# A change to a kernel

A Trainium2 kernel in raw Bass. Each change is traced through the code before it is run; then its result is given, and at the end why.

## The inputs

From the reference program:

~~~python
kernel_name = 'mk_prb_d1_jaxref_r4_1b7da6'
~~~

The reference program's inputs, by name, type and shape:

~~~text
L0_attn_hidden_states: float32 [1, 2048, 1024]
L0_attn_in_proj_w: float32 [10304, 1024]
L0_attn_conv_weight: float32 [6144, 4]
L0_attn_conv_bias: float32 [6144]
L0_attn_dt_bias: float32 [64]
L0_attn_A_log: float32 [64]
L0_attn_D: float32 [64]
L0_attn_norm_weight: float32 [4096]
L0_attn_out_proj_w: float32 [1024, 4096]
L0_ffn_W_base: float32 [1024, 1024]
L0_ffn_b_base: float32 [1024]
L0_ffn_W_router: float32 [8, 1024]
L0_ffn_A: float32 [8, 16, 1024]
L0_ffn_B: float32 [8, 1024, 16]
~~~

## The kernel

This version passes the check below. Parts that the changes do not touch are left out, as marked.

~~~python
import concourse.bass as bass
from concourse import mybir
from contextlib import ExitStack
F32 = mybir.dt.float32
F32R = mybir.dt.float32r
U32 = mybir.dt.uint32
ALU = mybir.AluOpType
ACT = mybir.ActivationFunctionType
L, DM, H, P, N, G = 2048, 1024, 64, 64, 128, 8
I = H * P
HPG = H // G
GC = I // G
TB = 512
NQ = L // TB
Q = 128
NC = TB // Q
KD = DM // 128
XT = GC // 128
NSET = XT + 2
KZ = GC // 128
OT = DM // 128
NE, RANK = 8, 16
EPS = 1e-5
LOG_ZERO = -104.0
NCONST = NSET * 4 + NSET + XT
BIAS0, NORM0 = 4 * NSET, 5 * NSET
PER_G = 14
SLOTS = 1 + NSET + 10 + 6 * PER_G + 17 + 4
K_DT, K_FIRST = 0, 1
K_X = 11
K_OUT = 7
K_TAIL = 20
def k_gate(g_is_0, j):
    return (7 if g_is_0 else 3) + j
NO_GROUP = -1
ACT_EV = 1 + NSET + G * XT + (G - 1) * NSET
DVE_EV = (G - 1) * OT + (1 + OT) + OT
PREPS = G + 1
S_STEPS = NC + 2
LN_STEPS = 4
CR_DENSE, CR_EVAC, CR_2, CR_Y = 4, 2, 2, 4
def layer_kernel(nc, x_tok, x_tr, w_slots, group_const, dt_bias, a_log, d_skip, b_base, lora_b, out_tr):
    ctx = ExitStack()
    with ctx:
        def sb(name, shape, dt=F32):
            return ctx.enter_context(nc.sbuf_tensor(name, shape, dt))
        def pb(name):
            return ctx.enter_context(nc.psum_tensor(name, [128, 512], F32))
        def sem(name):
            return ctx.enter_context(nc.semaphore(name))
        xn_hi = sb("xn_hi", [128, KD, TB], F32R)
        xn_lo = sb("xn_lo", [128, KD, TB], F32R)
        w_raw = [sb(f"w_raw{i}", [128, 1024]) for i in range(2)]
        w_hi = [sb(f"w_hi{i}", [128, 1024], F32R) for i in range(2)]
        w_lo = [sb(f"w_lo{i}", [128, 1024], F32R) for i in range(2)]
        xT = [sb(f"xT{i}", [128, XT, TB]) for i in range(2)]
        BC = [sb(f"BC{i}", [128, 2, TB]) for i in range(2)]
        BT, CT = ([bc[:, i, :] for bc in BC] for i in range(2))
# ... lines 59 to 75 left out
        E = sb("E", [128, HPG, Q])
# ... lines 77 to 95 left out
        x_next = [t[:].rearrange("p a b -> p (a b)") for t in (BC[0], conv_us)] * 2
# ... lines 97 to 120 left out
        def token_tiles(t):
            return [t[:, 2 * i:2 * i + 2, :].rearrange("p a b -> p (a b)") for i in range(t.shape[1] // 2)]
        xn_next = token_tiles(xT[0]) * 2
        x_first, xn_first = token_tiles(acc), token_tiles(xT[0]) + token_tiles(gate)
        cum_dram = nc.dram_tensor("cum_scratch", [NC, H, Q], F32).ap()
        bank = [pb("dense0"), pb("dense1")]
        pX, pCB, pD0, pU, pY, pS = pb("pX"), pb("pCB"), pb("pD0"), pb("pU"), pb("pY"), pb("pS")
        ln_banks = [pCB, pX, pU, pY]
        ln_banks_first = ln_banks + [pD0, pS] + bank
        const_loaded = sem("const_loaded")
        const_made = sem("const_made")
        zeroed = sem("zeroed")
        const_vec = sem("const_vec")
        const_act = sem("const_act")
        w_loaded = [sem("w_loaded0"), sem("w_loaded1")]
        hi_done = sem("hi_done")
        lo0_done = sem("lo0_done")
        lo1_done = sem("lo1_done")
        dense_done = sem("dense_done")
# ... lines 140 to 144 left out
        xn_done = sem("xn_done")
# ... lines 146 to 165 left out
        gate_done = sem("gate_done")
# ... lines 167 to 181 left out
        s2 = sem("s2")
# ... lines 183 to 187 left out
        s3 = sem("s3")
        z_done = sem("z_done")
        zhi_done = sem("zhi_done")
        def slot(q, g, k):
            return q * SLOTS + g * PER_G + k
        def dense_n(q, g, k, h):
            return q * (2 * SLOTS) + g * (2 * PER_G) + (2 * k + h + 1 + CR_DENSE)
        def act_n(q, g, j):
            return q * ACT_EV + g * (XT + NSET) + (1 + NSET + j + 1 + CR_EVAC)
# ... lines 197 to 200 left out
        def tail_n(q, i):
            return q * DVE_EV + (G * OT + 1 + i + 1 + CR_EVAC)
        def grp(q, g):
            return q * G + g
        def chunk(q, g, c):
            return q * (G * NC) + g * NC + c
        def post_n(q, g, j):
            return q * (G * NSET) + g * NSET + (j + 1)
        DT_ACT, DT_DVE, RT_DVE = 7, 19, 19
        block = ctx.enter_context(nc.Block())
        @block.sync
        def _(sp):
            def load_x(b, i, dst):
                sp.dma_start(dst[i], x_tok[bass.ds(b * TB + i * 128, 128), :]).then_inc(x_loaded[i], 16)
            load_x(0, 0, x_first)
            load_x(0, 1, x_first)
            sp.dma_start(w_raw[0][:], w_slots[0]).then_inc(w_loaded[0], 16)
            load_x(0, 2, x_first)
            load_x(0, 3, x_first)
            sp.dma_start(w_raw[1][:], w_slots[1]).then_inc(w_loaded[1], 16)
            for t, src in ((consts, group_const), (D_all, d_skip), (bb, b_base), (lora_sb, lora_b),
                           (dtb, dt_bias), (A_neg, a_log)):
                sp.dma_start(t[:], src).then_inc(const_loaded, 16)
            with sp.Fori(0, NQ) as q:
                def load_w(n, s):
                    sp.wait_ge(lo0_done, q * SLOTS + n - 1)
                    sp.wait_ge(lo1_done, q * SLOTS + n - 1)
                    sp.dma_start(w_raw[s][:], w_slots[n]).then_inc(w_loaded[s], 16)
                def load_pairs(first, end):
                    with sp.Fori(first, end) as pair:
                        for s in range(2):
                            sp.wait_ge(lo0_done, q * SLOTS + pair * 2 + (s - 1))
                            sp.wait_ge(lo1_done, q * SLOTS + pair * 2 + (s - 1))
                            sp.dma_start(w_raw[s][:], w_slots[bass.ds(pair * 2 + s, 1)].rearrange("o p f -> (o p) f"))\
                              .then_inc(w_loaded[s], 16)
                load_w(2, 0)
                load_w(3, 1)
                load_pairs(2, SLOTS // 2 - 7)
                sp.wait_ge(s2, chunk(q, 6, 3) * 2 + 2)
                sp.wait_ge(gate_done, grp(q, 7) * XT + XT)
                load_x(q + 1, 0, x_next)
                load_x(q + 1, 1, x_next)
                load_pairs(SLOTS // 2 - 7, SLOTS // 2 - 2)
                sp.wait_ge(xn_done, q * NC + (NC + 1 + CR_2))
                load_x(q + 1, 2, x_next)
                sp.wait_ge(xn_done, q * NC + (NC + 2 + CR_2))
                load_x(q + 1, 3, x_next)
                load_pairs(SLOTS // 2 - 2, SLOTS // 2 + 1)
            sp.wait_ge(out_stored, 16 + NQ * 64)
        @block.gpsimd
        def _(pool):
# ... lines 252 to 269 left out
            assert n_made == 15
            def lo_first_half(s, n):
                pool.wait_ge(hi_done, n)
                nc.gpsimd.tensor_tensor(w_lo[s][:, 0:512], w_raw[s][:, 0:512], w_hi[s][:, 0:512].bitcast(F32),
                                        ALU.subtract).then_inc(lo0_done, 1)
            def ln_inv(b, i):
                n = b * NC + i
                pool.wait_ge(ln_stat, n * LN_STEPS + LN_STEPS)
                nc.gpsimd.tensor_tensor(ln_r[:, i, 0:1], mv[:, i, 1:2], eps_t[:, 0:1], ALU.add).then_inc(ln_rstd, 1)
                pool.wait_ge(ln_rstd, n * 2 + 1)
                nc.gpsimd.tensor_tensor(ln_r[:, i, 1:2], ln_r[:, i, 0:1], eps_t[:, 1:2], ALU.pow).then_inc(ln_rstd, 1)
            ln_inv(0, 0)
            ln_inv(0, 1)
# ... lines 283 to 285 left out
            ln_inv(0, 3)
            for t in (halo, halo_out, S_all):
                nc.gpsimd.memset(t[:], 0.0).then_inc(zeroed, 1)
            def block_body(q):
                def lo(g, k):
                    lo_first_half(k % 2, q * (2 * SLOTS) + g * (2 * PER_G) + (2 * (k + 2) + 1))
                def lo_both(g, k):
                    lo(g, k)
                    pool.wait_ge(hi_done, q * (2 * SLOTS) + g * (2 * PER_G) + (2 * (k + 2) + 2))
                    nc.gpsimd.tensor_tensor(w_lo[k % 2][:, 512:1024], w_raw[k % 2][:, 512:1024],
                                            w_hi[k % 2][:, 512:1024].bitcast(F32), ALU.subtract).then_inc(lo1_done, 1)
                def chunk_pre(g, p, c):
                    n = chunk(q, g, c)
                    if c == 0:
                        pool.wait_ge(prep_done, q * PREPS + g + 2)
                    pool.wait_ge(y_step, n * 3 + CR_Y)
                    pool.wait_ge(ck_evac, n * 2 + 1)
                    nc.gpsimd.tensor_tensor(xD[:].rearrange("t (h p) -> t h p", h=HPG),
                                            x_ck[:].rearrange("t (h p) -> t h p", h=HPG),
                                            D_g[:].unsqueeze(2).broadcast_to([128, HPG, P]), ALU.mult)\
                        .then_inc(xd_done, 1)
                    pool.wait_ge(s_upd, grp(q, g) * S_STEPS + (c + 1 + 1))
                    nc.gpsimd.tensor_tensor(S_dec[:].rearrange("n (h p) -> n h p", h=HPG),
                                            S_cur[:].rearrange("n (h p) -> n h p", h=HPG),
                                            tok_g[:, 3 * NC + c, :].unsqueeze(2).broadcast_to([128, HPG, P]), ALU.mult)\
                        .then_inc(sdec_done, 1)
                    pool.wait_ge(cs_hi, n + 1)
                    for lo_part, raw, hi_part in ((C_lo, CT[p][:, c * Q:(c + 1) * Q], C_hi), (S_lo, S_cur[:], S_hi)):
                        ins = nc.gpsimd.tensor_tensor(lo_part[:], raw, hi_part[:].bitcast(F32), ALU.subtract)
                    ins.then_inc(cs_lo, 1)
                def wx_low(g, c):
                    pool.wait_ge(wx_hi_done, chunk(q, g, c) + 1)
                    nc.gpsimd.tensor_tensor(wx_lo[:], wx[:], wx_hi[:].bitcast(F32), ALU.subtract).then_inc(wx_lo_done, 1)
                def inv_rms(g, c):
                    n = chunk(q, g, c)
                    pool.wait_ge(sq_done, n + 1 + 1)
                    nc.gpsimd.tensor_tensor(rstd[:, 0:1], ssq[:], eps_t[:, 0:1], ALU.add).then_inc(rstd_done, 1)
                    pool.wait_ge(rstd_done, n * 2 + 1)
                    nc.gpsimd.tensor_tensor(rstd[:, 1:2], rstd[:, 0:1], eps_t[:, 1:2], ALU.pow).then_inc(rstd_done, 1)
                pool.wait_ge(lo1_done, q * SLOTS + 2)
                lo_both(0, K_DT)
                for j in range(NSET):
                    lo_both(0, K_FIRST + j)
                def group(g, p, first=False, last=False):
                    lo(g, k_gate(first, 0))
                    lo(g, k_gate(first, 1))
                    chunk_pre(g, p, 0)
                    lo(g, k_gate(first, 2))
                    wx_low(g, 0)
                    lo(g, k_gate(first, 3))
                    if not first:
                        lo(g, K_OUT)
                    inv_rms(g, 0)
                    chunk_pre(g, p, 1)
                    if first:
                        lo(g, K_X)
                        wx_low(g, 1)
                        lo(g, K_X + 1)
                    else:
                        lo(g, K_OUT + 1)
                        wx_low(g, 1)
                        lo(g, K_OUT + 2)
                        lo(g, K_OUT + 3)
                    inv_rms(g, 1)
                    chunk_pre(g, p, 2)
                    k = K_X + (2 if first else 0)
                    lo(g, k)
                    wx_low(g, 2)
                    k += 1
                    while k < K_X + (4 if first or last else 3):
                        lo(g, k)
                        k += 1
                    inv_rms(g, 2)
                    chunk_pre(g, p, 3)
                    if last:
                        ln_inv(q + 1, 0)
                        ln_inv(q + 1, 1)
                    lo(g, k)
                    wx_low(g, 3)
                    k += 1
                    while k < K_X + (7 if last else 6):
                        lo(g, k)
                        k += 1
                    inv_rms(g, 3)
                    if last:
                        lo(g, K_X + 7)
                        ln_inv(q + 1, 2)
                        ln_inv(q + 1, 3)
                        lo(g, K_X + 8)
                group(0, 0, first=True)
                with pool.Fori(0, 3) as pair:
                    group(pair * 2 + 1, 1)
                    group(pair * 2 + 2, 0)
                group(7, 1, last=True)
                for m in range(4):
                    lo(7, K_TAIL + m)
            with pool.Fori(0, NQ) as q:
                block_body(q)
        @block.scalar
        def _(act):
            act.sem_inc(evac_act, CR_EVAC)
            act.sem_inc(sq_done, 1)
            act.sem_inc(out_stored, 16)
            def split_hi(s, h):
                sl = slice(512 * h, 512 * h + 512)
                nc.scalar.activation(w_hi[s][:, sl], w_raw[s][:, sl], ACT.Copy).then_inc(hi_done, 1)
            def ln_high(b, i, banks=ln_banks):
                for h in range(2):
                    act.wait_ge(lnT_done, b * (2 * NC) + (2 * i + h + 1))
                    nc.scalar.activation(xn_hi[:, 4 * h:4 * h + 4, i * 128:(i + 1) * 128],
                                         banks[(2 * i + h) % len(banks)][:].rearrange("p (k t) -> p k t", k=4), ACT.Copy)\
                        .then_inc(xn_hi_done, 1)
            for i in range(NC):
                if i < 2:
                    act.wait_ge(w_loaded[i], 16)
                    split_hi(i, 0)
                    split_hi(i, 1)
                ln_high(0, i, ln_banks_first)
            act.wait_ge(const_loaded, 96)
            nc.scalar.activation(A_neg[:], A_neg[:], ACT.Exp).then_inc(const_act, 1)
            def block_body(q):
                n_dt = 0
                def dt_step(ins):
                    nonlocal n_dt
                    n_dt += 1
                    ins.then_inc(dt_act, 1)
                def dt_wait():
                    act.wait_ge(dt_act, q * DT_ACT + n_dt)
                def split(g, k):
                    s = k % 2
                    act.wait_ge(w_loaded[s], (q * (SLOTS // 2) + g * (PER_G // 2) + ((k + 2) // 2 + 1)) * 16)
                    for h in range(2):
                        act.wait_ge(dense_done, dense_n(q, g, k, h))
                        split_hi(s, h)
                def ev_conv(g, k, j, b):
                    r = j % 2
                    act.wait_ge(dense_done, dense_n(q, g if k >= K_X else 0, k, 1))
                    if j >= 2:
                        act.wait_ge(post, post_n(q, g + 1, j - 2))
                    elif k >= K_X:
                        act.wait_ge(gate_done, grp(q, g) * XT + (j + 2 + 1))
                    if j == 0:
                        act.wait_ge(prep_done, q * PREPS + g + 2)
# ... lines 429 to 527 left out
                def group(g, p, first=False, last=False):
                    def gate_unit(j):
                        split(g, k_gate(first, j))
                        ev_gate(g, first, j)
                    def x_unit(j):
                        split(g, K_X + j)
                        if not last:
                            if j >= 1:
                                tanh_conv(g, j - 1)
                            ev_conv(g, K_X + j, j, (K_X + j) % 2)
                    def out_unit(m):
                        if not first:
                            split(g, K_OUT + m)
                    gate_unit(0)
                    gate_unit(1)
                    chunk_1(g, p, 0, last)
                    split(g, k_gate(first, 2))
                    if not first:
                        z_high(g - 1, 3)
                    ev_gate(g, first, 2)
                    gate_unit(3)
                    out_unit(0)
                    if first:
                        router_exp()
                    mean_square(g, 0)
                    chunk_1(g, p, 1, last)
                    out_unit(1)
                    out_unit(2)
                    if first:
                        x_unit(0)
                        x_unit(1)
                    out_unit(3)
                    mean_square(g, 1)
                    if not first:
                        act.wait_ge(dense_done, dense_n(q, g, K_OUT + 3, 1))
                    z_high(g, 0)
                    if last:
                        router_copy()
                    chunk_1(g, p, 2, last)
                    x = [2, 4, 4, 6, 6] if first else [0, 3, 4, 6, 7] if last else [0, 2, 3, 5, 6]
                    for j in range(x[0], x[1]):
                        x_unit(j)
                    z_high(g, 1)
                    for j in range(x[1], x[2]):
                        x_unit(j)
                    mean_square(g, 2)
                    chunk_1(g, p, 3, last)
                    for j in range(x[2], x[3]):
                        x_unit(j)
                    z_high(g, 2)
                    for j in range(x[3], x[4]):
                        x_unit(j)
                    mean_square(g, 3)
                    if last:
                        x_unit(7)
                        z_high(7, 3)
                        x_unit(8)
                    else:
                        tanh_conv(g, 5)
# ... lines 587 to 591 left out
                def store(m):
                    act.wait_ge(evac_dve, tail_n(q, 2 * m + 1))
                    act.dma_start(out_tr[bass.ds(q, 1), :, 2 * m:2 * m + 2, :].rearrange("b p o t -> (b p) o t"),
                                  acc[:, 2 * m:2 * m + 2, :]).then_inc(out_stored, 16)
                ln_high(q + 1, 0)
                ln_high(q + 1, 1)
                split(7, K_TAIL)
                ln_high(q + 1, 2)
                split(7, K_TAIL + 1)
                store(0)
                ln_high(q + 1, 3)
                split(7, K_TAIL + 2)
                store(1)
                split(7, K_TAIL + 3)
                store(2)
                store(3)
            with act.Fori(0, NQ) as q:
                block_body(q)
        @block.tensor
        def _(pe):
            pe.sem_inc(dense_done, CR_DENSE)
            pe.wait_ge(const_made, 15)
            def ln_transpose(b, i, src=xn_next, banks=ln_banks):
                pe.wait_ge(xn_done, b * NC + (i + 1 + CR_2))
                for h in range(2):
                    if 2 * i + h >= len(banks):
                        pe.wait_ge(xn_lo_done, b * (2 * NC) + (2 * i + h - 4 + 1))
                    for t in range(4):
                        mm = nc.tensor.transpose(banks[(2 * i + h) % len(banks)][:, t * 128:(t + 1) * 128],
                                                 src[i][:, (4 * h + t) * 128:(4 * h + t + 1) * 128], ident[:])
                    mm.then_inc(lnT_done, 1)
            for i in range(NC):
                ln_transpose(0, i, xn_first, ln_banks_first)
            def block_body(q):
                def weights(g, k, h):
                    pe.wait_ge(lo0_done if h == 0 else lo1_done, slot(q, g, k) + 1)
                def w(k, t):
                    return (w_hi[k % 2][:, t * 128:(t + 1) * 128], w_lo[k % 2][:, t * 128:(t + 1) * 128])
                def three(out, lhs, rhs, start, stop):
                    nc.tensor.matmul(out, lhs[0], rhs[0], start=start, stop=False)
                    nc.tensor.matmul(out, lhs[0], rhs[1], start=False, stop=False)
# ... lines 633 to 646 left out
                def x_unit(g, first, j):
                    if j >= 2:
                        pe.wait_ge(evac_act, act_n(q, g, 4 + j - 2))
                    elif first:
                        pe.wait_ge(evac_act, act_n(q, g, 2 + j))
                    else:
                        pe.wait_ge(evac_dve, out_n(q, g, 6 + j))
                    in_unit(g, K_X + j, (K_X + j) % 2)
# ... lines 655 to 663 left out
                def out_units(g, m, tail=False):
                    k = (K_TAIL if tail else K_OUT) + m
                    for h in range(2):
                        i = 2 * m + h
                        if i >= 2:
                            pe.wait_ge(evac_dve, tail_n(q, i - 2) if tail else out_n(q, g, i - 2))
                        elif tail:
                            pe.wait_ge(evac_dve, ffn_n(q, 7 + i))
                        else:
                            pe.wait_ge(evac_act, act_n(q, g, 2 + i))
                        if i == 0:
                            pe.wait_ge(z_done, chunk(q, g if tail else g - 1, 3) * 2 + (2 + 4))
                        weights(g, k, h)
                        b = ((K_TAIL if tail else 3) + i) % 2
                        for t in range(KZ):
                            mm = three(bank[b][:], w(k, 4 * h + t), (z_hi[:, t, :], z_lo[:, t, :]), t == 0, t == KZ - 1)
                        mm.then_inc(dense_done, 1)
# ... lines 681 to 756 left out
                def group(g, p, first=False, last=False):
                    def x_units(n):
                        nonlocal j
                        for _ in range(n):
                            ffn_unit(j) if last else x_unit(g, first, j)
                            j += 1
                    def outs(m):
                        if not first:
                            out_units(g, m)
                    j = 0
                    gate_unit(g, first, 0)
                    gate_unit(g, first, 1)
                    chunk_1(g, 0, p)
                    gate_unit(g, first, 2)
                    if not first:
                        chunk_3(g - 1, 3)
                    gate_unit(g, first, 3)
                    n_x = [0, 2, 2, 0, 2, 0, 0] if first else [0, 0, 3, 1, 2, 1, 1] if last else [0, 0, 2, 1, 2, 1, 0]
                    chunk_2(g, 0, p)
                    outs(0)
                    x_units(n_x[0])
                    chunk_2b(g, 0)
                    chunk_1(g, 1, p)
                    outs(1)
                    outs(2)
                    x_units(n_x[1])
                    if last:
                        router_transpose()
                    chunk_2(g, 1, p)
                    chunk_3(g, 0)
                    outs(3)
                    chunk_2b(g, 1, last)
                    chunk_1(g, 2, p)
                    x_units(n_x[2])
                    chunk_2(g, 2, p)
                    chunk_3(g, 1)
                    x_units(n_x[3])
                    chunk_2b(g, 2)
                    chunk_1(g, 3, p)
                    x_units(n_x[4])
                    chunk_2(g, 3, p)
                    chunk_3(g, 2)
                    x_units(n_x[5])
                    chunk_2b(g, 3)
                    x_units(n_x[6])
                    if last:
                        chunk_3(7, 3)
                        x_units(1)
                group(0, 0, first=True)
                with pe.Fori(0, 3) as pair:
                    group(pair * 2 + 1, 1)
                    group(pair * 2 + 2, 0)
                group(7, 1, last=True)
                ln_transpose(q + 1, 0)
                ln_transpose(q + 1, 1)
                out_units(7, 0, tail=True)
                ln_transpose(q + 1, 2)
                out_units(7, 1, tail=True)
                ln_transpose(q + 1, 3)
                out_units(7, 2, tail=True)
                out_units(7, 3, tail=True)
            with pe.Fori(0, NQ) as q:
                block_body(q)
        @block.vector
        def _(dve):
            for s, n in ((evac_dve, CR_EVAC), (xn_done, CR_2), (y_step, CR_Y), (z_done, 4), (s_upd, 1)):
                dve.sem_inc(s, n)
            def lo_second_half(s, n):
                dve.wait_ge(hi_done, n)
                nc.vector.tensor_tensor(w_lo[s][:, 512:1024], w_raw[s][:, 512:1024], w_hi[s][:, 512:1024].bitcast(F32),
                                        ALU.subtract).then_inc(lo1_done, 1)
            def ln_stats(b, i, src=x_next):
                dve.wait_ge(x_loaded[i], (b + 1) * 16)
                for h in range(2):
                    nc.vector.bn_stats(stats[:, i, h, :], src[i][:, 512 * h:512 * h + 512]).then_inc(ln_stat, 1)
                dve.wait_ge(ln_stat, (b * NC + i) * LN_STEPS + 2)
                nc.vector.tensor_tensor(ln_sync[:, i:i + 1], stats[:, i, 0, 1:2], stats[:, i, 1, 1:2], ALU.add)\
                    .then_inc(ln_stat, 1)
                nc.vector.bn_aggr(mv[:, i, :], stats[:, i, :, :].rearrange("p a b -> p (a b)")).then_inc(ln_stat, 1)
            def ln_apply(b, i, src=x_next, dst=xn_next):
                if i >= 2 and dst is xn_next:
                    dve.wait_ge(lnT_done, b * (2 * NC) + (2 * (i - 2) + 2))
                dve.wait_ge(ln_rstd, (b * NC + i) * 2 + 2)
                nc.vector.tensor_scalar(dst[i], src[i], mv[:, i, 0:1], ln_r[:, i, 1:2],
                                        ALU.subtract, ALU.mult).then_inc(xn_done, 1)
            def ln_low(b, i, banks=ln_banks):
                for h in range(2):
                    dve.wait_ge(xn_hi_done, b * (2 * NC) + (2 * i + h + 1))
                    cols = slice(i * 128, (i + 1) * 128)
                    nc.vector.tensor_tensor(xn_lo[:, 4 * h:4 * h + 4, cols],
                                            banks[(2 * i + h) % len(banks)][:].rearrange("p (k t) -> p k t", k=4),
                                            xn_hi[:, 4 * h:4 * h + 4, cols].bitcast(F32), ALU.subtract)\
                        .then_inc(xn_lo_done, 1)
# ... lines 850 to 870 left out
            def heads(t):
                return t.rearrange("t (h p) -> t h p", h=HPG)
            def per_head(kind, c):
                return tok_g[:, kind * NC + c, :].unsqueeze(2).broadcast_to([128, HPG, P])
            def block_body(q):
                n_dt = n_rt = 0
                def dt_step(ins, wait=True):
                    nonlocal n_dt
                    n_dt += 1
                    ins.then_inc(dt_dve, 1)
                    if wait:
                        dve.wait_ge(dt_dve, q * DT_DVE + n_dt)
# ... lines 883 to 886 left out
                    if wait:
                        dve.wait_ge(rt_dve, q * RT_DVE + n_rt)
                def lo(g, k):
                    lo_second_half(k % 2, q * (2 * SLOTS) + g * (2 * PER_G) + (2 * (k + 2) + 2))
                def conv_taps(g, j):
                    r, n = j % 2, (post_n(q, g + 1, j) - 1) * 4
                    if j >= 2:
                        dve.wait_ge(post, post_n(q, g + 1, j - 2))
                    elif g is not NO_GROUP:
                        dve.wait_ge(gate_done, grp(q, g) * XT + (j + 2 + 1))
                    nc.vector.tensor_copy(conv_in[r][:, 0:3], halo_in[:, j, :]).then_inc(taps, 1)
                    dve.wait_ge(evac_act, act_n(q, g, 4 + j))
                    nc.vector.tensor_copy(halo_out[:, j, :], conv_in[r][:, TB:TB + 3])
                    for t in range(3):
                        dve.wait_ge(taps, n + t + 1)
                        nc.vector.scalar_tensor_tensor(out=conv_u[r], in0=conv_in[r][:, t:t + TB],
                                                       scalar=const_g[:, 4 * j + t:4 * j + t + 1], in1=conv_u[r],
                                                       op0=ALU.mult, op1=ALU.add).then_inc(taps, 1)
                def silu(g, j, p):
                    dve.wait_ge(tanh_done, post_n(q, g + 1, j))
                    dst = xT[p][:, j, :] if j < XT else (BT, CT)[j - XT][p]
                    nc.vector.scalar_tensor_tensor(out=dst, in0=conv_in[j % 2][:, 0:TB], scalar=1.0, in1=conv_u[j % 2],
                                                   op0=ALU.add, op1=ALU.mult).then_inc(post, 1)
# ... lines 910 to 1037 left out
                dve.wait_ge(dt_act, q * DT_ACT + 6)
                dt_step(nc.vector.tensor_tensor(tk_w, tk_dt, t_e, ALU.mult), wait=False)
                silu(-1, 4, 0)
                conv_taps(NO_GROUP, 5)
                silu(-1, 5, 0)
                dve.wait_ge(dt_dve, q * DT_DVE + DT_DVE)
                dve.wait_ge(lo1_done, q * SLOTS + (NSET + 3))
                prep(0)
                assert n_dt == DT_DVE, n_dt
                def router_top():
# ... lines 1048 to 1072 left out
                def group(g, p, first=False, last=False):
# ... lines 1074 to 1088 left out
                    def x_unit(j):
                        x_low(j)
                        x_conv(j)
# ... lines 1092 to 1144 left out
                    normalize(g, 2)
                    chunk_1(g, 3)
                    masked(g, 3)
                    if last:
                        ln_stats(q + 1, 0)
                        ln_stats(q + 1, 1)
                    x = [4, 5] if first or last else [3, 4]
                    x_unit(x[0])
                    if not first:
                        x_low(x[1])
                    if last:
                        ln_apply(q + 1, 0)
                        ln_apply(q + 1, 1)
                    chunk_2(g, 3)
# ... lines 1159 to 1169 left out
                    save_state(g)
                    if last:
                        x_unit(7)
                        ln_stats(q + 1, 2)
                        gated(7, 3)
                        gated_lo(7, 3)
                        ln_stats(q + 1, 3)
                        x_unit(8)
                    else:
                        silu(g, 5, 1 - p)
# ... lines 1180 to 1184 left out
                    group(pair * 2 + 1, 1)
                    group(pair * 2 + 2, 0)
                group(7, 1, last=True)
                ln_low(q + 1, 0)
                ln_apply(q + 1, 2)
                ln_low(q + 1, 1)
                ln_apply(q + 1, 3)
                for m in range(4):
                    out_adds(7, m, tail=True)
                    lo(7, K_TAIL + m)
                    if m < 2:
                        ln_low(q + 1, m + 2)
            with dve.Fori(0, NQ) as q:
                block_body(q)
def _tile_slot(np, rows):
    return np.ascontiguousarray(rows.reshape(128, KD, 128).transpose(2, 1, 0)).reshape(128, KD * 128)
def _pack_weights(np, w_in, w_router, w_out, w_base, lora_a):
# ... lines 1202 to 1242 left out
def kernel(**inputs):
# ... lines 1244 to 1262 left out
    args = [nc.dram_tensor(n, v.shape, mybir.dt.from_np(v.dtype), kind="ExternalInput").ap() for n, v in arrays.items()]
    args.append(nc.dram_tensor("out_tr_dram", (NQ, 128, OT, TB), F32, kind="ExternalOutput").ap())
# ... lines 1265 to 1269 left out
~~~

## The check

Each version is built for the chip and then run in the instruction-level simulator with its race detector on. The run must end, and the outputs must be finite and agree with the reference within bounds. A version can fail by a data race, a semaphore race, a deadlock, NaN or inf, wrong values, a read of memory that it has not written, or a refusal by the build. The simulator fills memory that was never written with NaN and refuses most reads of bytes that still belong to an earlier tile.

## Change 1, to the kernel above

~~~diff
--- before.py
+++ after.py
@@ -51,8 +51,7 @@
         xn_hi = sb("xn_hi", [128, KD, TB], F32R)
         xn_lo = sb("xn_lo", [128, KD, TB], F32R)
         w_raw = [sb(f"w_raw{i}", [128, 1024]) for i in range(2)]
-        w_hi = [sb(f"w_hi{i}", [128, 1024], F32R) for i in range(2)]
-        w_lo = [sb(f"w_lo{i}", [128, 1024], F32R) for i in range(2)]
+        w_hl = [sb(f"w_hl{i}", [128, 2, 2, 512], F32R) for i in range(2)]
         xT = [sb(f"xT{i}", [128, XT, TB]) for i in range(2)]
         BC = [sb(f"BC{i}", [128, 2, TB]) for i in range(2)]
         BT, CT = ([bc[:, i, :] for bc in BC] for i in range(2))
@@ -123,6 +122,7 @@
         xn_next = token_tiles(xT[0]) * 2
         x_first, xn_first = token_tiles(acc), token_tiles(xT[0]) + token_tiles(gate)
         cum_dram = nc.dram_tensor("cum_scratch", [NC, H, Q], F32).ap()
+        w_split = nc.dram_tensor("w_split", [2 * SLOTS, 128, 1024], F32).ap()
         bank = [pb("dense0"), pb("dense1")]
         pX, pCB, pD0, pU, pY, pS = pb("pX"), pb("pCB"), pb("pD0"), pb("pU"), pb("pY"), pb("pS")
         ln_banks = [pCB, pX, pU, pY]
@@ -132,7 +132,9 @@
         zeroed = sem("zeroed")
         const_vec = sem("const_vec")
         const_act = sem("const_act")
-        w_loaded = [sem("w_loaded0"), sem("w_loaded1")]
+        raw_loaded = [sem("raw_loaded0"), sem("raw_loaded1")]
+        w_stored = [[sem(f"w_stored{s}{h}") for h in range(2)] for s in range(2)]
+        w_loaded = [[sem(f"w_loaded{s}{h}") for h in range(2)] for s in range(2)]
         hi_done = sem("hi_done")
         lo0_done = sem("lo0_done")
         lo1_done = sem("lo1_done")
@@ -188,8 +190,8 @@
         s3 = sem("s3")
         z_done = sem("z_done")
         zhi_done = sem("zhi_done")
-        def slot(q, g, k):
-            return q * SLOTS + g * PER_G + k
+        def load_n(q, g, k):
+            return (q - 1) * (SLOTS // 2) + g * (PER_G // 2) + (k // 2 + 1)
         def dense_n(q, g, k, h):
             return q * (2 * SLOTS) + g * (2 * PER_G) + (2 * k + h + 1 + CR_DENSE)
         def act_n(q, g, j):
@@ -212,40 +214,68 @@
         def _(sp):
             def load_x(b, i, dst):
                 sp.dma_start(dst[i], x_tok[bass.ds(b * TB + i * 128, 128), :]).then_inc(x_loaded[i], 16)
+            def half(s, h):
+                return w_hl[s][:, h, :, :].rearrange("p a b -> p (a b)").bitcast(F32)
             load_x(0, 0, x_first)
             load_x(0, 1, x_first)
-            sp.dma_start(w_raw[0][:], w_slots[0]).then_inc(w_loaded[0], 16)
+            sp.dma_start(w_raw[0][:], w_slots[0]).then_inc(raw_loaded[0], 16)
             load_x(0, 2, x_first)
             load_x(0, 3, x_first)
-            sp.dma_start(w_raw[1][:], w_slots[1]).then_inc(w_loaded[1], 16)
+            sp.dma_start(w_raw[1][:], w_slots[1]).then_inc(raw_loaded[1], 16)
             for t, src in ((consts, group_const), (D_all, d_skip), (bb, b_base), (lora_sb, lora_b),
                            (dtb, dt_bias), (A_neg, a_log)):
                 sp.dma_start(t[:], src).then_inc(const_loaded, 16)
-            with sp.Fori(0, NQ) as q:
-                def load_w(n, s):
-                    sp.wait_ge(lo0_done, q * SLOTS + n - 1)
-                    sp.wait_ge(lo1_done, q * SLOTS + n - 1)
-                    sp.dma_start(w_raw[s][:], w_slots[n]).then_inc(w_loaded[s], 16)
+            def block_body(q, first_block, last_block):
+                def split_pairs(first, end, load=True):
+                    with sp.Fori(first, end) as pair:
+                        for s in range(2):
+                            sp.wait_ge(lo0_done, pair * 2 + (s - 1))
+                            sp.dma_start(w_split[bass.ds(pair * 4 + (2 * s - 4), 1)].rearrange("o p f -> (o p) f"),
+                                         half(s, 0)).then_inc(w_stored[s][0], 16)
+                            sp.wait_ge(lo1_done, pair * 2 + (s - 1))
+                            sp.dma_start(w_split[bass.ds(pair * 4 + (2 * s - 3), 1)].rearrange("o p f -> (o p) f"),
+                                         half(s, 1)).then_inc(w_stored[s][1], 16)
+                            if load:
+                                sp.dma_start(w_raw[s][:],
+                                             w_slots[bass.ds(pair * 2 + s, 1)].rearrange("o p f -> (o p) f"))\
+                                  .then_inc(raw_loaded[s], 16)
                 def load_pairs(first, end):
                     with sp.Fori(first, end) as pair:
                         for s in range(2):
-                            sp.wait_ge(lo0_done, q * SLOTS + pair * 2 + (s - 1))
-                            sp.wait_ge(lo1_done, q * SLOTS + pair * 2 + (s - 1))
-                            sp.dma_start(w_raw[s][:], w_slots[bass.ds(pair * 2 + s, 1)].rearrange("o p f -> (o p) f"))\
-                              .then_inc(w_loaded[s], 16)
-                load_w(2, 0)
-                load_w(3, 1)
-                load_pairs(2, SLOTS // 2 - 7)
-                sp.wait_ge(s2, chunk(q, 6, 3) * 2 + 2)
-                sp.wait_ge(gate_done, grp(q, 7) * XT + XT)
-                load_x(q + 1, 0, x_next)
-                load_x(q + 1, 1, x_next)
-                load_pairs(SLOTS // 2 - 7, SLOTS // 2 - 2)
-                sp.wait_ge(xn_done, q * NC + (NC + 1 + CR_2))
-                load_x(q + 1, 2, x_next)
-                sp.wait_ge(xn_done, q * NC + (NC + 2 + CR_2))
-                load_x(q + 1, 3, x_next)
-                load_pairs(SLOTS // 2 - 2, SLOTS // 2 + 1)
+                            for h in range(2):
+                                sp.wait_ge(dense_done, q * (2 * SLOTS) + pair * 4 + (2 * s + h + 1))
+                                sp.dma_start(half(s, h),
+                                             w_split[bass.ds(pair * 4 + (2 * s + h), 1)].rearrange("o p f -> (o p) f"))\
+                                  .then_inc(w_loaded[s][h], 16)
+                def load_next():
+                    for s in range(2):
+                        for h in range(2):
+                            if first_block:
+                                sp.wait_ge(w_stored[s][h], (SLOTS // 2) * 16)
+                            sp.wait_ge(dense_done, (q + 1) * (2 * SLOTS) + (2 * s + h + 1))
+                            sp.dma_start(half(s, h), w_split[2 * s + h]).then_inc(w_loaded[s][h], 16)
+                pairs = split_pairs if first_block else load_pairs
+                pairs(1, SLOTS // 2 - 7)
+                if not last_block:
+                    sp.wait_ge(s2, chunk(q, 6, 3) * 2 + 2)
+                    sp.wait_ge(gate_done, grp(q, 7) * XT + XT)
+                    load_x(q + 1, 0, x_next)
+                    load_x(q + 1, 1, x_next)
+                pairs(SLOTS // 2 - 7, SLOTS // 2 - 2)
+                if not last_block:
+                    sp.wait_ge(xn_done, q * NC + (NC + 1 + CR_2))
+                    load_x(q + 1, 2, x_next)
+                    sp.wait_ge(xn_done, q * NC + (NC + 2 + CR_2))
+                    load_x(q + 1, 3, x_next)
+                pairs(SLOTS // 2 - 2, SLOTS // 2)
+                if first_block:
+                    split_pairs(SLOTS // 2, SLOTS // 2 + 1, load=False)
+                if not last_block:
+                    load_next()
+            block_body(0, True, False)
+            with sp.Fori(1, NQ - 1) as q:
+                block_body(q, False, False)
+            block_body(NQ - 1, False, True)
             sp.wait_ge(out_stored, 16 + NQ * 64)
         @block.gpsimd
         def _(pool):
@@ -270,7 +300,7 @@
             assert n_made == 15
             def lo_first_half(s, n):
                 pool.wait_ge(hi_done, n)
-                nc.gpsimd.tensor_tensor(w_lo[s][:, 0:512], w_raw[s][:, 0:512], w_hi[s][:, 0:512].bitcast(F32),
+                nc.gpsimd.tensor_tensor(w_hl[s][:, 0, 1, :], w_raw[s][:, 0:512], w_hl[s][:, 0, 0, :].bitcast(F32),
                                         ALU.subtract).then_inc(lo0_done, 1)
             def ln_inv(b, i):
                 n = b * NC + i
@@ -286,14 +316,15 @@
             ln_inv(0, 3)
             for t in (halo, halo_out, S_all):
                 nc.gpsimd.memset(t[:], 0.0).then_inc(zeroed, 1)
-            def block_body(q):
+            def block_body(q, first_block, last_block):
                 def lo(g, k):
-                    lo_first_half(k % 2, q * (2 * SLOTS) + g * (2 * PER_G) + (2 * (k + 2) + 1))
+                    if first_block:
+                        lo_first_half(k % 2, g * (2 * PER_G) + (2 * (k + 2) + 1))
                 def lo_both(g, k):
                     lo(g, k)
-                    pool.wait_ge(hi_done, q * (2 * SLOTS) + g * (2 * PER_G) + (2 * (k + 2) + 2))
-                    nc.gpsimd.tensor_tensor(w_lo[k % 2][:, 512:1024], w_raw[k % 2][:, 512:1024],
-                                            w_hi[k % 2][:, 512:1024].bitcast(F32), ALU.subtract).then_inc(lo1_done, 1)
+                    pool.wait_ge(hi_done, g * (2 * PER_G) + (2 * (k + 2) + 2))
+                    nc.gpsimd.tensor_tensor(w_hl[k % 2][:, 1, 1, :], w_raw[k % 2][:, 512:1024],
+                                            w_hl[k % 2][:, 1, 0, :].bitcast(F32), ALU.subtract).then_inc(lo1_done, 1)
                 def chunk_pre(g, p, c):
                     n = chunk(q, g, c)
                     if c == 0:
@@ -322,10 +353,11 @@
                     nc.gpsimd.tensor_tensor(rstd[:, 0:1], ssq[:], eps_t[:, 0:1], ALU.add).then_inc(rstd_done, 1)
                     pool.wait_ge(rstd_done, n * 2 + 1)
                     nc.gpsimd.tensor_tensor(rstd[:, 1:2], rstd[:, 0:1], eps_t[:, 1:2], ALU.pow).then_inc(rstd_done, 1)
-                pool.wait_ge(lo1_done, q * SLOTS + 2)
-                lo_both(0, K_DT)
-                for j in range(NSET):
-                    lo_both(0, K_FIRST + j)
+                if first_block:
+                    pool.wait_ge(lo1_done, 2)
+                    lo_both(0, K_DT)
+                    for j in range(NSET):
+                        lo_both(0, K_FIRST + j)
                 def group(g, p, first=False, last=False):
                     lo(g, k_gate(first, 0))
                     lo(g, k_gate(first, 1))
@@ -357,7 +389,7 @@
                         k += 1
                     inv_rms(g, 2)
                     chunk_pre(g, p, 3)
-                    if last:
+                    if last and not last_block:
                         ln_inv(q + 1, 0)
                         ln_inv(q + 1, 1)
                     lo(g, k)
@@ -369,26 +401,28 @@
                     inv_rms(g, 3)
                     if last:
                         lo(g, K_X + 7)
-                        ln_inv(q + 1, 2)
-                        ln_inv(q + 1, 3)
+                        if not last_block:
+                            ln_inv(q + 1, 2)
+                            ln_inv(q + 1, 3)
                         lo(g, K_X + 8)
                 group(0, 0, first=True)
                 with pool.Fori(0, 3) as pair:
                     group(pair * 2 + 1, 1)
                     group(pair * 2 + 2, 0)
                 group(7, 1, last=True)
-                for m in range(4):
+                for m in range(2):
                     lo(7, K_TAIL + m)
-            with pool.Fori(0, NQ) as q:
-                block_body(q)
+            block_body(0, True, False)
+            with pool.Fori(1, NQ - 1) as q:
+                block_body(q, False, False)
+            block_body(NQ - 1, False, True)
         @block.scalar
         def _(act):
             act.sem_inc(evac_act, CR_EVAC)
             act.sem_inc(sq_done, 1)
             act.sem_inc(out_stored, 16)
             def split_hi(s, h):
-                sl = slice(512 * h, 512 * h + 512)
-                nc.scalar.activation(w_hi[s][:, sl], w_raw[s][:, sl], ACT.Copy).then_inc(hi_done, 1)
+                nc.scalar.activation(w_hl[s][:, h, 0, :], w_raw[s][:, 512 * h:512 * h + 512], ACT.Copy).then_inc(hi_done, 1)
             def ln_high(b, i, banks=ln_banks):
                 for h in range(2):
                     act.wait_ge(lnT_done, b * (2 * NC) + (2 * i + h + 1))
@@ -397,13 +431,13 @@
                         .then_inc(xn_hi_done, 1)
             for i in range(NC):
                 if i < 2:
-                    act.wait_ge(w_loaded[i], 16)
+                    act.wait_ge(raw_loaded[i], 16)
                     split_hi(i, 0)
                     split_hi(i, 1)
                 ln_high(0, i, ln_banks_first)
             act.wait_ge(const_loaded, 96)
             nc.scalar.activation(A_neg[:], A_neg[:], ACT.Exp).then_inc(const_act, 1)
-            def block_body(q):
+            def block_body(q, first_block, last_block):
                 n_dt = 0
                 def dt_step(ins):
                     nonlocal n_dt
@@ -412,11 +446,13 @@
                 def dt_wait():
                     act.wait_ge(dt_act, q * DT_ACT + n_dt)
                 def split(g, k):
-                    s = k % 2
-                    act.wait_ge(w_loaded[s], (q * (SLOTS // 2) + g * (PER_G // 2) + ((k + 2) // 2 + 1)) * 16)
-                    for h in range(2):
-                        act.wait_ge(dense_done, dense_n(q, g, k, h))
-                        split_hi(s, h)
+                    s, n = k % 2, g * (PER_G // 2) + (k // 2 + 1)
+                    if first_block:
+                        act.wait_ge(raw_loaded[s], (n + 1) * 16)
+                        for h in range(2):
+                            act.wait_ge(dense_done, dense_n(0, g, k, h))
+                            act.wait_ge(w_stored[s][h], n * 16)
+                            split_hi(s, h)
                 def ev_conv(g, k, j, b):
                     r = j % 2
                     act.wait_ge(dense_done, dense_n(q, g if k >= K_X else 0, k, 1))
@@ -593,20 +629,23 @@
                     act.wait_ge(evac_dve, tail_n(q, 2 * m + 1))
                     act.dma_start(out_tr[bass.ds(q, 1), :, 2 * m:2 * m + 2, :].rearrange("b p o t -> (b p) o t"),
                                   acc[:, 2 * m:2 * m + 2, :]).then_inc(out_stored, 16)
-                ln_high(q + 1, 0)
-                ln_high(q + 1, 1)
+                if not last_block:
+                    ln_high(q + 1, 0)
+                    ln_high(q + 1, 1)
                 split(7, K_TAIL)
-                ln_high(q + 1, 2)
+                if not last_block:
+                    ln_high(q + 1, 2)
                 split(7, K_TAIL + 1)
                 store(0)
-                ln_high(q + 1, 3)
-                split(7, K_TAIL + 2)
+                if not last_block:
+                    ln_high(q + 1, 3)
                 store(1)
-                split(7, K_TAIL + 3)
                 store(2)
                 store(3)
-            with act.Fori(0, NQ) as q:
-                block_body(q)
+            block_body(0, True, False)
+            with act.Fori(1, NQ - 1) as q:
+                block_body(q, False, False)
+            block_body(NQ - 1, False, True)
         @block.tensor
         def _(pe):
             pe.sem_inc(dense_done, CR_DENSE)
@@ -622,11 +661,15 @@
                     mm.then_inc(lnT_done, 1)
             for i in range(NC):
                 ln_transpose(0, i, xn_first, ln_banks_first)
-            def block_body(q):
+            def block_body(q, first_block, last_block):
                 def weights(g, k, h):
-                    pe.wait_ge(lo0_done if h == 0 else lo1_done, slot(q, g, k) + 1)
+                    if first_block:
+                        pe.wait_ge(lo0_done if h == 0 else lo1_done, g * PER_G + (k + 1))
+                    else:
+                        pe.wait_ge(w_loaded[k % 2][h], load_n(q, g, k) * 16)
                 def w(k, t):
-                    return (w_hi[k % 2][:, t * 128:(t + 1) * 128], w_lo[k % 2][:, t * 128:(t + 1) * 128])
+                    cols = slice(t % 4 * 128, t % 4 * 128 + 128)
+                    return (w_hl[k % 2][:, t // 4, 0, cols], w_hl[k % 2][:, t // 4, 1, cols])
                 def three(out, lhs, rhs, start, stop):
                     nc.tensor.matmul(out, lhs[0], rhs[0], start=start, stop=False)
                     nc.tensor.matmul(out, lhs[0], rhs[1], start=False, stop=False)
@@ -807,23 +850,28 @@
                     group(pair * 2 + 1, 1)
                     group(pair * 2 + 2, 0)
                 group(7, 1, last=True)
-                ln_transpose(q + 1, 0)
-                ln_transpose(q + 1, 1)
+                if not last_block:
+                    ln_transpose(q + 1, 0)
+                    ln_transpose(q + 1, 1)
                 out_units(7, 0, tail=True)
-                ln_transpose(q + 1, 2)
+                if not last_block:
+                    ln_transpose(q + 1, 2)
                 out_units(7, 1, tail=True)
-                ln_transpose(q + 1, 3)
+                if not last_block:
+                    ln_transpose(q + 1, 3)
                 out_units(7, 2, tail=True)
                 out_units(7, 3, tail=True)
-            with pe.Fori(0, NQ) as q:
-                block_body(q)
+            block_body(0, True, False)
+            with pe.Fori(1, NQ - 1) as q:
+                block_body(q, False, False)
+            block_body(NQ - 1, False, True)
         @block.vector
         def _(dve):
             for s, n in ((evac_dve, CR_EVAC), (xn_done, CR_2), (y_step, CR_Y), (z_done, 4), (s_upd, 1)):
                 dve.sem_inc(s, n)
             def lo_second_half(s, n):
                 dve.wait_ge(hi_done, n)
-                nc.vector.tensor_tensor(w_lo[s][:, 512:1024], w_raw[s][:, 512:1024], w_hi[s][:, 512:1024].bitcast(F32),
+                nc.vector.tensor_tensor(w_hl[s][:, 1, 1, :], w_raw[s][:, 512:1024], w_hl[s][:, 1, 0, :].bitcast(F32),
                                         ALU.subtract).then_inc(lo1_done, 1)
             def ln_stats(b, i, src=x_next):
                 dve.wait_ge(x_loaded[i], (b + 1) * 16)
@@ -872,7 +920,7 @@
                 return t.rearrange("t (h p) -> t h p", h=HPG)
             def per_head(kind, c):
                 return tok_g[:, kind * NC + c, :].unsqueeze(2).broadcast_to([128, HPG, P])
-            def block_body(q):
+            def block_body(q, first_block, last_block):
                 n_dt = n_rt = 0
                 def dt_step(ins, wait=True):
                     nonlocal n_dt
@@ -887,7 +935,8 @@
                     if wait:
                         dve.wait_ge(rt_dve, q * RT_DVE + n_rt)
                 def lo(g, k):
-                    lo_second_half(k % 2, q * (2 * SLOTS) + g * (2 * PER_G) + (2 * (k + 2) + 2))
+                    if first_block:
+                        lo_second_half(k % 2, g * (2 * PER_G) + (2 * (k + 2) + 2))
                 def conv_taps(g, j):
                     r, n = j % 2, (post_n(q, g + 1, j) - 1) * 4
                     if j >= 2:
@@ -1041,7 +1090,8 @@
                 conv_taps(NO_GROUP, 5)
                 silu(-1, 5, 0)
                 dve.wait_ge(dt_dve, q * DT_DVE + DT_DVE)
-                dve.wait_ge(lo1_done, q * SLOTS + (NSET + 3))
+                if first_block:
+                    dve.wait_ge(lo1_done, NSET + 3)
                 prep(0)
                 assert n_dt == DT_DVE, n_dt
                 def router_top():
@@ -1145,14 +1195,14 @@
                     normalize(g, 2)
                     chunk_1(g, 3)
                     masked(g, 3)
-                    if last:
+                    if last and not last_block:
                         ln_stats(q + 1, 0)
                         ln_stats(q + 1, 1)
                     x = [4, 5] if first or last else [3, 4]
                     x_unit(x[0])
                     if not first:
                         x_low(x[1])
-                    if last:
+                    if last and not last_block:
                         ln_apply(q + 1, 0)
                         ln_apply(q + 1, 1)
                     chunk_2(g, 3)
@@ -1170,10 +1220,12 @@
                     save_state(g)
                     if last:
                         x_unit(7)
-                        ln_stats(q + 1, 2)
+                        if not last_block:
+                            ln_stats(q + 1, 2)
                         gated(7, 3)
                         gated_lo(7, 3)
-                        ln_stats(q + 1, 3)
+                        if not last_block:
+                            ln_stats(q + 1, 3)
                         x_unit(8)
                     else:
                         silu(g, 5, 1 - p)
@@ -1185,17 +1237,21 @@
                     group(pair * 2 + 1, 1)
                     group(pair * 2 + 2, 0)
                 group(7, 1, last=True)
-                ln_low(q + 1, 0)
-                ln_apply(q + 1, 2)
-                ln_low(q + 1, 1)
-                ln_apply(q + 1, 3)
+                if not last_block:
+                    ln_low(q + 1, 0)
+                    ln_apply(q + 1, 2)
+                    ln_low(q + 1, 1)
+                    ln_apply(q + 1, 3)
                 for m in range(4):
                     out_adds(7, m, tail=True)
-                    lo(7, K_TAIL + m)
                     if m < 2:
-                        ln_low(q + 1, m + 2)
-            with dve.Fori(0, NQ) as q:
-                block_body(q)
+                        lo(7, K_TAIL + m)
+                        if not last_block:
+                            ln_low(q + 1, m + 2)
+            block_body(0, True, False)
+            with dve.Fori(1, NQ - 1) as q:
+                block_body(q, False, False)
+            block_body(NQ - 1, False, True)
 def _tile_slot(np, rows):
     return np.ascontiguousarray(rows.reshape(128, KD, 128).transpose(2, 1, 0)).reshape(128, KD * 128)
 def _pack_weights(np, w_in, w_router, w_out, w_base, lora_a):
~~~

### Trace

1. The hunks, in order.
 - `w_hi`/`w_lo` become `w_hl[s]` [128, half, hi/lo, 512].
 - DRAM scratch `w_split` [244,128,1024] is added.
 - `w_loaded` becomes `raw_loaded[s]`, `w_stored[s][h]` and `w_loaded[s][h]`.
 - `slot` becomes `load_n`.
 - SP: block 0 stores split halves and loads raw; blocks 1 to 3 load split halves. x loads are skipped in the last block.
 - Pool, ACT and DVE: the hi/lo work runs only in block 0, without tail slots 2 and 3. Next-block LN is skipped in the last block.
 - PE: `weights` waits on `lo*_done` in block 0 and `w_loaded` later; `w` gets new slices.
 - All engines: block 0, `Fori(1, 3)`, block 3.

2. Constants. I = 4096, GC = 512, XT = 4, NSET = 6, SLOTS = 1+6+10+84+17+4 = 122, SLOTS//2 = 61. The last slot is 7*14+23 = 121. Each `w_hl` takes 2*2*512*4 = 8192 bytes per partition, equal to the old hi plus lo, so SBUF does not grow. Semaphores grow from 2 to 10 in this place. The total is partly left out; the Trainium skill's overview gives 256 in all, and the visible names are far below that.

3. Which slot does `split_pairs` store? With pair=1, s=0 it waits `lo0_done` >= 1 (slot 0) and writes row 0; after `lo1_done` >= 1 it writes row 1; then it loads raw slot 2. With pair=30, s=1 it waits 60 (slot 59) and writes rows 118 and 119. With pair=61, s=1 it waits 122 and writes rows 242 and 243. The ranges 1..53, 54..58, 59..60 and 61 cover slots 0..121; raw loads cover 2..121. Rows are 2*slot+h, in bounds. The store also reads the hi part; lo waits `hi_done` first, so that write is ordered through the lo increment.

4. Can raw be overwritten under a reader? The load of slot n follows both lo waits for n-2. Each lo waits on its half's hi, so ACT, Pool and DVE have all read it.

5. Can ACT overwrite `w_hl` under a store? `split(g,k)` handles slot g*14+k+2, with n = g*7+k//2+1. k=0, g=0 gives raw 2*16 and stored 1*16, the store of slot 0. The last is `split(7, K_TAIL+1)`: n = 49+10+1 = 60, slot 121, needing the 60th store for s=1, slot 119, issued at pair 60. The `dense_n` wait keeps PE's reads ahead. Pool and DVE lo writes come after that hi. This closes.

6. Is a semaphore shared by two DMAs in flight? The next store on `w_stored[s][h]` needs the lo of slot n+2, whose hi waited for the previous full count. The next raw load needs lo, which followed a `raw_loaded` wait. The skill's DMA page warns about two in-flight DMAs filling one count; here at most one per semaphore is in flight.

7. DRAM read after write. `load_next` in block 0 waits `w_stored[s][h]` >= 61*16 before reading row 2s+h. All four waits are on SP, before any `load_pairs`. The skill says completion semaphores, not queue order, order DMAs, and all 61 stores per semaphore are counted.

8. Is SBUF free when a load overwrites it? `load_next` in block 0, s=0, h=0 waits `dense_done` >= 245. Slot 120 half 0 reaches 240+1+4 = 245; s=1, h=1 waits 248, which is slot 121 half 1: 243+1+4. In `load_pairs`, q=1, pair=1, s=0, h=0 waits 244+5 = 249; slot 0 half 0 of block 1 gives 244+1+4 = 249. Pair=60, s=1, h=1: 244+240+4 = 488; slot 119 half 1: 244+238+1+1+4 = 488. These agree. The rest of `in_unit` is left out, but the removed `split` used the same per-half `dense_n` condition to overwrite the same half.

9. PE counts. Block 1 slot 0: `load_n` = 1, from `load_next`. Slot 121: 49+11 = 60, plus 1 = 61, the load at pair 60. Block 2 slot 0: 62. Block 3 slot 121: 2*61+61 = 183, and the loads are 1+60+1+60+1+60 = 183. One load per semaphore is in flight, since each awaits the dense use of its predecessor.

10. Layout. `half(s,h)` is hi 512 then lo 512, stored and reloaded the same way. `w(k,t)` takes half t//4 and columns t%4*128; t=5 gives half 1, 128..255, formerly 640..767. The match is exact. Both DMA sides are F32 by `.bitcast(F32)`, so no cast is asked of HWDGE. Whether the builder objects to F32R matmul operands whose bytes came through an F32 DMA: the Trainium skill does not say. This stays open as a risk.

11. Does SP's later load condition deadlock? A load now needs dense of slot n-2, not lo of n-2. x loads 0 and 1 follow pair 53, which needs dense of slot 105 (group 7, `K_OUT`). PE reaches it at `outs(0)`, before any dependence on next-block LN. x load 2 follows pair 58, needing dense of slot 115 (x unit 6), and `xn_done` for tile 0. DVE runs `ln_apply(q+1, 0)` and `ln_apply(q+1, 1)` before `x_unit(7)` and `ln_stats(q+1, 2)`; PE's unit 6 comes before its unit 7. Pair 59 needs dense 116 and 117, both before tail slot 118. `load_next` needs 120 and 121, before the next block. No cycle shows.

12. Block 0 on the same question: SP's stores sit ahead of raw loads that already needed the same lo values. `w_stored` adds only DMA completion. Pair 61 needs lo of 120 and 121, made by `for m in range(2)` in Pool and `if m < 2` in DVE.

13. `lo1_done` has two writers. Pool starts after `lo1_done` >= 2 and makes slots 2..8; DVE waits for NSET+3 = 9 before its later lo work. Both guards survive in block 0, the only block with increments.

14. Did removed waits order something else? In blocks 1 to 3 PE no longer follows Pool and DVE through lo counts, and ACT no longer follows PE through `split`.
 - `z_high` at group start keeps its explicit `dense_n` wait. In group 0, `z_high(0, 0)` follows `ev_gate`, whose body is left out.
 - `BC[0]` and `conv_us` reuse keeps `s2` and `gate_done`, and pair 53's dense wait covers `out_units` with its `z_done` wait.
 - `ln_high` keeps `lnT_done`, `ln_low` keeps `xn_hi_done`.
 - `chunk_1`, `chunk_2`, `chunk_3`, `first_unit` and `ev_gate` are left out in part, so their waits cannot be tested.

15. Last block. Stats, rstd, apply, transpose, high, low and x loads for q+1 are all absent together, so no orphan wait is printed. `tail_n` counts `evac_dve`, to which the printed LN code adds nothing. ACT still issues four stores: 16+4*64 closes the final wait. Splits and lo are absent in later blocks, and nothing printed there waits on `hi_done` or `lo*_done`.

16. Python integers for q in blocks 0 and 3 meet `bass.ds(q, 1)` and plain products; prologue calls already use integer offsets.

17. Weighing. Every printed count agrees. The riskiest new access is the reload over `w_hl` from `w_split`, closed by `sp.wait_ge(w_stored[s][h], (SLOTS // 2) * 16)` and the `dense_done` waits. Remaining doubts are a race in unseen chunk code formerly ordered by lo waits, and an F32R check in the build. The forecast is a pass.

Verdict before the run: it passes the check (chance of passing: 77 in 100).

### Result

The version passed the check. It also gave the right result on a Trainium2 chip.

## Why change 1 passed

A near version was refused by the build:

~~~text
ValueError: only gpsimd can initiate dmas that cast (dtypes that differ, or float32r to float32r), but attempted to cast in_=AP(tensor=SBTensorHandle(name='w_hl0', shape=VecI64([128, 2, 2, 512]), dtype=dt.float32r, base_partition=0, manual_sbuf_range=None, manual_base_name=None, donated_from=None), offset=0, ap=[[2048, 128], [1, 1024]], const_val=None, runtime_checks=(), dep_tracking_offset=None) to out=AP(tensor=DRamTensorHandle(name='w_split', shape=VecI64([244, 128, 1024]), dtype=dt.float32r, base_partition=0, manual_sbuf_range=None, manual_base_name=None, donated_from=None), offset=RuntimeValue(val=BinaryOp(left=RuntimeValue(val=BinaryOp(left=RuntimeValue(val=BinaryOp(left=RuntimeValue(v [cut]
~~~

From that version to this one:

~~~diff
--- before.py
+++ after.py
@@ -123,5 +123,5 @@
         x_first, xn_first = token_tiles(acc), token_tiles(xT[0]) + token_tiles(gate)
         cum_dram = nc.dram_tensor("cum_scratch", [NC, H, Q], F32).ap()
-        w_split = nc.dram_tensor("w_split", [2 * SLOTS, 128, 1024], F32R).ap()
+        w_split = nc.dram_tensor("w_split", [2 * SLOTS, 128, 1024], F32).ap()
         bank = [pb("dense0"), pb("dense1")]
         pX, pCB, pD0, pU, pY, pS = pb("pX"), pb("pCB"), pb("pD0"), pb("pU"), pb("pY"), pb("pS")
@@ -216,5 +216,5 @@
                 sp.dma_start(dst[i], x_tok[bass.ds(b * TB + i * 128, 128), :]).then_inc(x_loaded[i], 16)
             def half(s, h):
-                return w_hl[s][:, h, :, :].rearrange("p a b -> p (a b)")
+                return w_hl[s][:, h, :, :].rearrange("p a b -> p (a b)").bitcast(F32)
             load_x(0, 0, x_first)
             load_x(0, 1, x_first)
~~~

The build could most easily have refused the new DMAs over `w_hl`, which is declared F32R. The message states the rule: only gpsimd may start a DMA that casts, and float32r to float32r counts as a cast. The Trainium skill's DMA page agrees: a float32r source is read as float32, so a float32r destination always casts. The near version had `w_split` as F32R and `half(s, h)` without a bitcast, and its message names `w_hl0` and `w_split`, both float32r, on a store that SP issues. Here `w_split` is F32 and `half` ends in `.bitcast(F32)`, so store and reload are plain F32 copies. A refused build shows nothing about the counts.

Those hold by the code. The first reload waits `sp.wait_ge(w_stored[s][h], (SLOTS // 2) * 16)`, all 61 stores of that semaphore, before it reads DRAM; the skill orders dependent DMAs by completion semaphore only. Each overwrite of a half waits for the matmuls that read it: 245 for slot 120, half 0, of block 0. PE's last wait is on load 183, and 3 + 3*60 = 183 loads are issued.

The trace in hindsight. The forecast was right. One line of step 14 is wrong: the explicit `dense_n` wait stands in front of `z_high(g, 0)` in the middle of the group, while the `z_high(g - 1, 3)` near the group's start has no such wait printed, and the `split` before it no longer waits in blocks 1 to 3. Step 10 met the deciding point: both DMA sides are F32 by `.bitcast(F32)`. Steps 7 to 9 closed the order and counts of the reloads; their 245, 248, 249, 488, 62 and 183 recount correctly. Step 10 left open whether the builder objects to F32R matmul operands filled by an F32 DMA; the result settles that it does not for this reload from the DRAM scratch `w_split`, and the chip's result was right. Steps 11 and 14 rested partly on left-out bodies such as `chunk_1`, `chunk_2`, `chunk_3` and `ev_gate`; the pass settles for the simulator that the removed waits were not needed there.

To carry over. When a change spills float32r tiles through DRAM on the sync queue, check that both DMA sides are viewed as F32, then count the store completions before the first reload and the last readers before each overwrite.
